# A change to a kernel

A Trainium2 kernel in raw Bass. Each change is traced through the code before it is run; then its result is given, and at the end why.

## The inputs

From the reference program:

~~~python
kernel_name = 'mk_cond_resid_d4_seqx_r4_e2dbf8'
~~~

The reference program's inputs, by name, type and shape:

~~~text
x: float32 [64, 64, 512]
itok_B_1_198: int32 [64]
itok_Bx257_0_4111: int32 [64, 257]
itok_B_37_3939: int32 [64]
itok_B_0_15: int32 [64]
itok_B_0_6: int32 [64]
L0_cond_weights: float32 [200, 64, 64]
L1_cond_Wq: float32 [512, 512]
L1_cond_Wk: float32 [256, 512]
L1_cond_Wv: float32 [256, 512]
L1_cond_Wo: float32 [512, 512]
L1_cond_q_norm_scale: float32 [64]
L1_cond_k_norm_scale: float32 [64]
L1_cond_k_blocks: float32 [4112, 4, 16, 64]
L1_cond_v_blocks: float32 [4112, 4, 16, 64]
L2_cond_W: float32 [16, 512, 512]
L2_cond_b: float32 [16, 512]
L3_cond_W: float32 [512, 512]
L3_cond_A: float32 [8, 16, 512]
L3_cond_Bm: float32 [8, 512, 16]
L3_cond_scalings: float32 [8]
~~~

## The kernel

This version passes the check below. Parts that the changes do not touch are left out, as marked.

~~~python
from contextlib import ExitStack
import concourse.bass as bass
from concourse import mybir
F32 = mybir.dt.float32
I32 = mybir.dt.int32
F32R = mybir.dt.float32r
ALU = mybir.AluOpType
ACT = mybir.ActivationFunctionType
AXX = mybir.AxisListType.X
NB, T, D = 64, 64, 512
PAIRS = NB // 2
P = 128
KC = D // P
H, G, HD = 8, 4, 64
GP = G // 2
BLOCK, NBLK, NPOOL = 16, 257, 4112
WINDOW = 256
SCALE = 256.0 ** -0.5
EPS = 1e-6
SLOTS = 21
SPAN = SLOTS * BLOCK
CH = SPAN // 3
NCH = 3
WSLOTS = 5
NW = NB * WSLOTS
SLOT_MAX = NBLK - SLOTS
A_MAX = (NBLK * BLOCK - T) - BLOCK * SLOT_MAX
MASKW = SPAN + A_MAX
BIG = float(1 << 17)
NEG = -1e30
KVW = 2 * G * HD
E, NA, RANK, S0 = 16, 8, 16, 200
N_CONST = 18
PI = 3.141592653589793
C1, C2 = 6.28125, 0.0019353071795864769
MAGIC = 12582912.0
class Pair:
    def __init__(self, i, par):
        self.i, self.par, self.n = i, par, i * 2 + par
    def move(self, by):
        return Pair(self.i + (self.par + by) // 2, (self.par + by) % 2)
def at(tile, per_tile, i):
    return tile * per_tile + (i + 1)
def wait(eng, sem, value):
    if isinstance(value, int) and value <= 0:
        return
    eng.wait_ge(sem, value)
def wait_all(eng, passed, *pairs):
    for sem, value in pairs:
        wait(eng, sem, value)
    eng.sem_inc(passed, 1)
def exact_products(mm, out, pairs, start, stop):
    todo = [(l, r) for lh, ll, rh, rl in pairs for l, r in ((lh, rh), (lh, rl), (ll, rh))]
    for i, (l, r) in enumerate(todo):
        last = mm(out, l, r, start=start and i == 0, stop=stop and i == len(todo) - 1)
    return last
def build(nc, t, out):
    ctx = ExitStack()
    with ctx:
        def sb(name, shape, dt=F32):
            return ctx.enter_context(nc.sbuf_tensor(name, shape, dt))
        def sem(name):
            return ctx.enter_context(nc.semaphore(name))
        bank = [ctx.enter_context(nc.psum_tensor(f"bank{i}", [P, 512], F32)) for i in range(8)]
        x1_d = nc.dram_tensor("x1_scratch", [PAIRS, P, D], F32).ap()
        qt_d = nc.dram_tensor("qt_scratch", [PAIRS, P, D], F32).ap()
        kv_d = nc.dram_tensor("kv_scratch", [NB * T, KVW], F32).ap()
        tab_d = nc.dram_tensor("tab_scratch", [NB, SLOTS], F32).ap()
        tabw_d = nc.dram_tensor("tabw_scratch", [NB, WSLOTS], F32).ap()
# ... lines 70 to 82 left out
        NWL = KC * D * 2 + KC * P + D
        wlh = sb("wlh", [P, NWL], F32R)
        wll = sb("wll", [P, NWL], F32R)
        def late(tile, which):
            a, n = {"wo": (0, D), "w3": (KC * D, D), "a": (2 * KC * D, P), "b": (2 * KC * D + KC * P, D)}[which]
            k = 1 if which == "b" else KC
            return tile[:, a:a + k * n].rearrange("p (k n) -> p k n", k=k)
# ... lines 90 to 102 left out
        s_idx = sem("indices_ready")
        s_w0i = sem("w0_index_ready")
        s_g = [sem(f"w0_in{i}") for i in range(4)]
        s_arg = sem("angles_ready")
        s_sin = sem("sines_ready")
        s_cond = sem("cond_in")
        s_wqh = sem("wqkv_high")
        s_wq = sem("wqkv_split")
        s_wlh = sem("late_high")
        s_wl = sem("late_split")
        s_xth = sem("x1t_high")
        s_sum = sem("rotation_summed")
        s_rsum = sem("rotation_half")
        s_ri = sem("norm_ready")
        s_xin = sem("x_in")
        s_bd = sem("w0_block_ready")
# ... lines 119 to 123 left out
        s_kvps = sem("kv_done")
        s_qe = sem("q_copied")
        s_kve = sem("kv_copied")
        s_var = sem("variance_ready")
        s_sd = sem("deviation_ready")
        s_rope = sem("rope_step")
        s_qr = sem("rotated_ready")
# ... lines 131 to 134 left out
        s_kvo = sem("kv_out")
        pa = ExitStack()
        with pa:
            def sa(name, shape, dt=F32):
                return pa.enter_context(nc.sbuf_tensor(name, shape, dt))
# ... lines 140 to 147 left out
            X = sa("X", [P, D])
            X1 = sa("X1", [P, D])
            XTH = sa("XTH", [P, KC, P], F32R)
            XTL = sa("XTL", [P, KC, P], F32R)
            QK = sa("QK", [P, H + G, HD])
            SQ = sa("SQ", [P, H + G, HD])
            RT = sa("RT", [P, H + G, HD])
            KVR = sa("KVR", [P, KVW])
            QR = sa("QR", [P, H, HD])
            QT = sa("QT", [P, 2, KC, T])
            ss = sa("ss", [P, H + G])
            var = sa("var", [P, H + G])
            sd = sa("sd", [P, H + G])
            ri = sa("ri", [P, H + G])
# ... lines 162 to 191 left out
            mxi = sa("mxi", [NB, WSLOTS], I32)
            mxf = sa("mxf", [NB, WSLOTS])
            sl21 = sa("sl21", [NB, SLOTS])
            sl5 = sa("sl5", [NB, WSLOTS])
            tabi = sa("tabi", [NB, NBLK], I32)
            tabf = sa("tabf", [NB, NBLK])
            junk = sa("junk", [NB, NBLK])
            tab21 = sa("tab21", [NB, SLOTS])
            tab5 = sa("tab5", [NB, WSLOTS])
            twb = sa("twb", [NB, NW])
            trb = sa("trb", [NB, NB, SLOTS])
            ew = sa("ew", [NB, NW])
            flat = trig[0:NB, :, :, :].rearrange("p a b c -> p (a b c)")
            MR = NB * SLOTS
            mr = [flat[:, i * MR:(i + 1) * MR] for i in range(3)] + [wlr[0:NB, i * MR:(i + 1) * MR] for i in range(2)]
            later = wlr[0:NB, 2 * MR:2 * MR + WSLOTS * NW].rearrange("p (a b) -> p a b", a=WSLOTS)
            has, oldi, newi = (flat[:, 3 * MR + i * SPAN:3 * MR + (i + 1) * SPAN] for i in range(3))
            phys = sa("phys", [NB, SLOTS, BLOCK])
            idi = sa("idi", [2 * 32, NB], I32)
            idf = sa("idf", [2 * 32, NB])
            pe16i = sa("pe16i", [2 * 32, 1], I32)
            pe16 = sa("pe16", [2 * 32, 1])
            adi = sa("adi", [P, NB], I32)
# ... lines 215 to 219 left out
            N_SMALL = 11
            block = pa.enter_context(nc.Block())
            def bodies(eng, body, between={}):
                cuts = sorted({1, PAIRS - 3, PAIRS - 2, PAIRS - 1, PAIRS} | set(between))
                begin = 0
                for cut in cuts:
                    if cut + 1 - begin <= 2:
                        for p in range(begin, cut + 1):
                            body(p)
                    else:
                        with eng.Fori(begin, cut + 1) as p:
                            body(p)
                    begin = cut + 1
                    if cut in between:
                        between[cut]()
            def has_pair(q):
                return not isinstance(q, int) or 0 <= q < PAIRS
            PREP = {}
            @block.vector
            def _(dve):
                n = [0]
                def step(ins, name=None):
                    n[0] += 1
                    ins.then_inc(s_prep, 1)
                    if name:
                        PREP[name] = n[0]
                    dve.wait_ge(s_prep, n[0])
# ... lines 247 to 249 left out
                step(v.tensor_copy(pmf[:, :], pm[:, :]))
                v.tensor_scalar(g0i[:, :], cb[:, :], float(T), pmf[:, 0:1], ALU.mult, ALU.add).then_inc(s_w0i, 1)
                dve.wait_ge(s_small, 16 * N_SMALL)
                step(v.tensor_scalar(pos[:, :], kvb[:, :], pmf[:, 0:1], None, ALU.add))
# ... lines 254 to 256 left out
                def each(ins_of):
                    for k, turn in both:
                        n[0] += 1
                        ins_of(k, turn).then_inc(s_prep, 1)
                    dve.wait_ge(s_prep, n[0])
# ... lines 262 to 266 left out
                each(lambda k, turn: v.tensor_scalar(tr[:, k], tr[:, k], -3.1415925, None, ALU.max))
                v.tensor_scalar(nsc[:, :, :], nsc[:, :, :], 1.0, None, ALU.add).then_inc(s_arg, 1)
                dve.wait_ge(s_arg, 1)
                step(v.tensor_scalar(nscn[:, :, :], nsc[:, :, :], -1.0, None, ALU.mult))
                def tables(a, b):
                    hh = HD // 2
                    for q in range(2):
                        def w(tile, c):
                            return tile[:, q, c:c + hh].unsqueeze(1).to_broadcast([P, b - a, hh])
                        v.tensor_tensor(tab1[:, q, a:b, 0:hh], trk[:, 1, a:b], w(nsc, 0), ALU.mult)
                        v.tensor_tensor(tab1[:, q, a:b, hh:HD], trk[:, 1, a:b], w(nsc, hh), ALU.mult)
                        v.tensor_tensor(tab2[:, q, a:b, 0:hh], trk[:, 0, a:b], w(nsc, 0), ALU.mult)
                        step(v.tensor_tensor(tab2[:, q, a:b, hh:HD], trk[:, 0, a:b], w(nscn, hh), ALU.mult))
                def indices():
                    for i_, f_, j_, g_ in ((kvi, kvf, ti, slot0), (kri, krf, kr2, kr3)):
                        step(v.tensor_copy(f_[:, :], i_[:, :]))
                        yield
                        step(v.tensor_scalar(j_[:, :], f_[:, :], float(1 - WINDOW), 0.0, ALU.add, ALU.max))
                        yield
                        step(v.tensor_scalar(j_[:, :], j_[:, :], 4, None, ALU.arith_shift_right))
                        yield
# ... lines 288 to 323 left out
                    step(v.tensor_copy(mxf[:, :], mxi[:, :]))
                    yield
                    step(v.scalar_tensor_tensor(c80[:, :, :].rearrange("p a b -> p (a b)"), u80[:, :], bcf[:, 0:1],
                                                v80[:, :], ALU.add, ALU.mult))
                    yield
                    dve.wait_ge(s_tabin, 32)
                    dve.wait_ge(s_wq, KC)
                    for i in range(WSLOTS):
                        step(v.tensor_scalar(ew[:, :], twb[:, :], tab5[:, i:i + 1], None, ALU.is_equal))
                        yield
                        step(v.scalar_tensor_tensor(later[:, i, :], f257[:, :], mxf[:, i:i + 1], ew[:, :],
                                                    ALU.is_lt, ALU.mult), "later")
                        yield
# ... lines 337 to 377 left out
                def first(q):
                    dve.wait_ge(s_xin, at(q, 16, 15))
                    dve.wait_ge(s_l0, at(q, 1, 0))
                    wait(dve, s_x1o, 16 * q)
                    wait(dve, s_xtp, q)
                    v.tensor_tensor(X1[:, :], bank[0][:, :], X[:, :], ALU.add).then_inc(s_x1, 1)
                def turned(q):
                    dve.wait_ge(s_xth, at(q, 1, 0))
                    v.tensor_tensor(XTL[:, :, :].rearrange("p a b -> p (a b)"), bank[1][:, :],
                                    XTH[:, :, :].rearrange("p a b -> p (a b)").bitcast(F32),
                                    ALU.subtract).then_inc(s_xt, 1)
                def body(p):
                    if has_pair(p + 1):
                        turned(p + 1)
                    if has_pair(p + 2):
                        first(p + 2)
                    if not has_pair(p):
                        return
                    R = 5
                    pp = bass.ds(p, 1)
                    dve.wait_ge(s_kve, at(p, 1, 0))
                    wait(dve, s_qr, p)
                    v.tensor_reduce(ss[:, :], SQ[:, :, :], AXX, ALU.add).then_inc(s_rope, 1)
                    for q, (a, b) in enumerate(((0, H), (H, H + G))):
                        v.tensor_tensor(RT[:, a:b, :], QK[:, a:b, :],
                                        tab1[:, q, pp, :].to_broadcast([P, b - a, HD]), ALU.mult).then_inc(s_rope, 1)
                    dve.wait_ge(s_rope, at(p, R, 0))
                    v.tensor_scalar(var[:, :], ss[:, :], 1.0 / HD, EPS, ALU.mult, ALU.add).then_inc(s_var, 1)
                    for q, (a, b) in enumerate(((0, H), (H, H + G))):
                        v.tensor_tensor(SQ[:, a:b, :], QK[:, a:b, :],
                                        tab2[:, q, pp, :].to_broadcast([P, b - a, HD]), ALU.mult).then_inc(s_rope, 1)
                    dve.wait_ge(s_rope, at(p, R, R - 1))
                    dve.wait_ge(s_sd, at(p, 1, 0))
                    v.reciprocal(ri[:, :], sd[:, :]).then_inc(s_ri, 1)
                def split(high, low, raw):
                    return v.tensor_tensor(low, raw, high.bitcast(F32), ALU.subtract)
                first(0)
                for k in range(KC):
                    dve.wait_ge(s_wqh, k + 1)
                    split(wqh[:, k, :], wql[:, k, :], wqkv[:, k, :]).then_inc(s_wq, 1)
                turned(0)
                first(1)
# ... lines 420 to 422 left out
                def go_on(n_steps):
                    def run():
                        for _ in range(n_steps):
                            next(work)
                    return run
                def late_low(i):
                    def run():
                        dve.wait_ge(s_wlh, i + 1)
                        part = slice(i * 1024, (i + 1) * 1024)
                        split(wlh[:, part], wll[:, part], wlr[:, part]).then_inc(s_wl, 1)
                        if i == 4:
                            dve.wait_ge(s_wlh, 6)
                            low = slice(32, 32 + E)
                            split(bparts[low, :], bparts[low, :], b2r[low, :]).then_inc(s_wl, 1)
                    return run
# ... lines 438 to 445 left out
            def _(sp):
# ... lines 447 to 461 left out
                ):
                    sp.dma_start(dst, src).then_inc(s_small, 16)
                for k in range(KC):
                    sp.dma_start(wqkv[:, k, :], t["wqkv"][k * P:(k + 1) * P, :]).then_inc(s_wqkv[k], 16)
# ... lines 466 to 469 left out
                def body(p):
                    if has_pair(p + 1):
                        sp.wait_ge(s_x1, at(p + 1, 1, 0))
                        sp.dma_start(x1_d[bass.ds(p + 1, 1)], X1[:, :]).then_inc(s_x1o, 16)
                    if has_pair(p + 2):
                        sp.dma_start(X[:, :], x_v[bass.ds(p + 2, 1)]).then_inc(s_xin, 16)
                    if has_pair(p - 1):
                        sp.wait_ge(s_qr, at(p - 1, 1, 0))
                        sp.dma_start(kvd_v[bass.ds(p - 1, 1)], KVR[:, :]).then_inc(s_kvo, 16)
                        sp.wait_ge(s_qt, at(p - 1, 1, 0))
                        sp.dma_start(qt_d[bass.ds(p - 1, 1)],
                                     QT[:, :, :, :].rearrange("p b c t -> p (b c t)")).then_inc(s_qto, 16)
                def tables_round():
                    sp.wait_ge(s_prep, PREP["tables"])
                    sp.dma_start(tab_d, tab21[:, :]).then_inc(s_tabout, 16)
                    sp.dma_start(tabw_d, tab5[:, :]).then_inc(s_tabout, 16)
                    sp.wait_ge(s_tabout, 32)
                    sp.dma_start(twb[:, :], tabw_d.rearrange("b s -> (b s)").partition_broadcast(NB)
                                 ).then_inc(s_tabin, 16)
                    sp.dma_start(trb[:, :, :].rearrange("p b s -> p (b s)"),
                                 tab_d.rearrange("b s -> (b s)").partition_broadcast(NB)).then_inc(s_tabin, 16)
                def late_weights():
                    sp.wait_ge(s_const, N_CONST)
                    sp.wait_ge(s_lw, 1)
                    for dst, src in (
                        (late(wlr, "wo"), t["woT"].rearrange("(k p) n -> p k n", p=P)),
                        (late(wlr, "w3"), t["w3T"].rearrange("(k p) n -> p k n", p=P)),
                        (late(wlr, "a"), t["aT"].rearrange("(k p) n -> p k n", p=P)),
                        (late(wlr, "b")[:, 0, :], t["bT"]),
                        (b2r[0:E, :], t["b2"]),
                        (b2r[32:32 + E, :], t["b2"]),
                    ):
                        sp.dma_start(dst, src).then_inc(s_wlate, 16)
                bodies(sp, body, {13: tables_round, 23: late_weights})
                sp.wait_ge(s_x1o, 16 * PAIRS)
                sp.wait_ge(s_kvo, 16 * PAIRS)
                sp.wait_ge(s_qto, 16 * PAIRS)
            @block.gpsimd
            def _(pool):
                made = [0]
                def make(ins):
                    made[0] += 1
                    ins.then_inc(s_const, 1)
                    pool.wait_ge(s_const, made[0])
                for tile, step, base, up in ((pm[0:T, :], 0, 0, 1), (pm[T:P, :], 0, 0, 1), (i257[:, :], 1, 0, 0),
                                             (i80i[:, :], 1, 0, 0), (bco[:, :], 0, 1, T), (mxi[:, :], 1, 0, WSLOTS),
# ... lines 516 to 529 left out
                assert made[0] == N_CONST
                pool.wait_ge(s_w0i, 1)
                for q in range(PAIRS):
                    pool.indirect_dma_start(out=g0[:, q, :], out_offset=None, in_=t["w0"],
                                            in_offset=bass.IndirectOffsetOnAxis(ap=g0i[:, q:q + 1], axis=0)
                                            ).then_inc(s_g[q % 4], 16)
                def block_of(q):
                    for half in range(2):
                        rows = slice(half * T, (half + 1) * T)
                        if half == 0:
                            wait_all(pool, s_pass_pool, (s_l0, q))
                        else:
                            wait_all(pool, s_pass_pool, (s_bd, at(q, 2, 0)))
                        nc.gpsimd.tensor_copy(bd[rows, rows], g0[rows, bass.ds(q, 1), :].rearrange("p o c -> p (o c)")
                                              ).then_inc(s_bd, 1)
                for i in range(4):
                    pool.wait_ge(s_g[i], 16 * (PAIRS // 4))
                block_of(0)
                block_of(1)
                def body(p):
                    if has_pair(p + 2):
                        block_of(p + 2)
                    if not has_pair(p):
                        return
                    hh = HD // 2
                    g = nc.gpsimd
                    pool.wait_ge(s_rope, at(p, 5, 4))
                    g.tensor_tensor(RT[:, :, 0:hh], RT[:, :, 0:hh], SQ[:, :, hh:HD], ALU.add).then_inc(s_rsum, 1)
                    pool.wait_ge(s_rsum, at(p, 1, 0))
                    g.tensor_tensor(RT[:, :, hh:HD], RT[:, :, hh:HD], SQ[:, :, 0:hh], ALU.add).then_inc(s_sum, 1)
                    pool.wait_ge(s_sum, at(p, 1, 0))
                    pool.wait_ge(s_ri, at(p, 1, 0))
                    wait(pool, s_qtp, p)
                    wait(pool, s_kvo, 16 * p)
                    g.tensor_tensor(QR[:, :, :], RT[:, 0:H, :], ri[:, 0:H].unsqueeze(2).to_broadcast([P, H, HD]),
                                    ALU.mult)
                    g.tensor_tensor(KVR[:, 0:G * HD].rearrange("p (g d) -> p g d", g=G), RT[:, H:H + G, :],
                                    ri[:, H:H + G].unsqueeze(2).to_broadcast([P, G, HD]),
                                    ALU.mult).then_inc(s_qr, 1)
                bodies(pool, body)
            @block.scalar
            def _(act):
                def copy(dst, src):
                    return nc.scalar.activation(dst, src, ACT.Copy)
                def turned(q):
                    act.wait_ge(s_xtp, at(q, 1, 0))
                    wait(act, s_kvps, q)
                    copy(XTH[:, :, :].rearrange("p a b -> p (a b)"), bank[1][:, :]).then_inc(s_xth, 1)
                for k in range(KC):
                    act.wait_ge(s_wqkv[k], 16)
                    copy(wqh[:, k, :], wqkv[:, k, :]).then_inc(s_wqh, 1)
                turned(0)
                act.wait_ge(s_arg, 1)
                nc.scalar.activation(trk, tr, ACT.Sin).then_inc(s_sin, 1)
                def late_high(i):
                    def run():
                        act.wait_ge(s_wlate, 16 * 7)
                        part = slice(i * 1024, (i + 1) * 1024)
                        copy(wlh[:, part], wlr[:, part]).then_inc(s_wlh, 1)
                        if i == 4:
                            copy(bparts[:, :], b2r[:, :]).then_inc(s_wlh, 1)
                    return run
                def body(p):
                    if has_pair(p):
                        act.wait_ge(s_qps, at(p, 1, 0))
                        wait(act, s_rope, 5 * p)
                        wait(act, s_sum, p)
                        bq = bank[2][:, :].rearrange("p (h d) -> p h d", h=H)
                        copy(QK[:, 0:H, :], bq)
                        nc.scalar.activation(SQ[:, 0:H, :], bq, ACT.Square).then_inc(s_qe, 1)
                    if has_pair(p + 1):
                        turned(p + 1)
                    if has_pair(p):
                        act.wait_ge(s_kvps, at(p, 1, 0))
                        wait(act, s_kvo, 16 * p)
                        bk = bank[3][:, 0:G * HD].rearrange("p (g d) -> p g d", g=G)
                        copy(QK[:, H:H + G, :], bk)
                        nc.scalar.activation(SQ[:, H:H + G, :], bk, ACT.Square)
                        copy(KVR[:, G * HD:KVW], bank[3][:, G * HD:KVW]).then_inc(s_kve, 1)
                    if has_pair(p - 1):
                        wait(act, s_qto, 16 * (p - 1))
                        act.wait_ge(s_qtp, at(p - 1, 1, 0))
                        copy(QT[:, :, :, :].rearrange("p b c t -> p c b t"),
                             bank[4][:, :].rearrange("p (c b t) -> p c b t", c=KC, b=2)).then_inc(s_qt, 1)
                    if has_pair(p):
                        act.wait_ge(s_var, at(p, 1, 0))
                        nc.scalar.activation(sd[:, :], var[:, :], ACT.Sqrt).then_inc(s_sd, 1)
                bodies(act, body, {p: late_high(i) for i, p in enumerate((25, 26, 27, 28, 29))})
            @block.tensor
            def _(pe):
                mm = nc.tensor.matmul
                def counts():
                    pe.wait_ge(s_prep, PREP["later"])
                    for i2 in range(WSLOTS):
                        for i in range(WSLOTS):
                            last = mm(bank[5][0:NB, i2 * BLOCK:(i2 + 1) * BLOCK],
                                      later[:, i, :].rearrange("p (b s) -> p b s", s=WSLOTS)[:, :, i2],
                                      v80[:, i * BLOCK:(i + 1) * BLOCK], start=(i == 0), stop=(i == WSLOTS - 1))
                    last.then_inc(s_cnt, 1)
                def writers():
                    pe.wait_ge(s_prep, PREP["uc"])
                    for m in range(SLOTS):
                        for i in range(WSLOTS):
                            last = mm(bank[6][0:NB, m * BLOCK:(m + 1) * BLOCK],
                                      mr[i].rearrange("p (b s) -> p b s", s=SLOTS)[:, :, m],
                                      uc[:, i, :], start=(i == 0), stop=(i == WSLOTS - 1))
                    last.then_inc(s_lw, 1)
                def turn_indices():
                    pe.wait_ge(s_prep, PREP["idx"])
                    for k, tile in enumerate((oldi, newi)):
                        for c in range(NCH):
                            a = (k * NCH + c) * NB
                            last = nc.tensor.transpose(bank[7][0:CH, a:a + NB], tile[:, c * CH:(c + 1) * CH],
                                                       ident[0:NB, 0:NB])
                    last.then_inc(s_idxT, 1)
                def l0(q):
                    pe.wait_ge(s_xin, at(q, 16, 15))
                    pe.wait_ge(s_bd, at(q, 2, 1))
                    wait(pe, s_x1, q)
                    mm(bank[0][:, :], bd[:, :], X[:, :], start=True, stop=True).then_inc(s_l0, 1)
                def xt(q):
                    pe.wait_ge(s_x1, at(q, 1, 0))
                    wait(pe, s_xt, q)
                    for k in range(KC):
                        last = nc.tensor.transpose(bank[1][:, k * P:(k + 1) * P], X1[:, k * P:(k + 1) * P],
                                                   ident[:, :])
                    last.then_inc(s_xtp, 1)
                def body(p):
                    if has_pair(p):
                        pe.wait_ge(s_xt, at(p, 1, 0))
                        wait(pe, s_qe, p)
                        exact_products(mm, bank[2][:, :], [(XTH[:, k, :], XTL[:, k, :], wqh[:, k, 0:512],
                                                            wql[:, k, 0:512]) for k in range(KC)],
                                       True, True).then_inc(s_qps, 1)
                        wait(pe, s_kve, p)
                        exact_products(mm, bank[3][:, :], [(XTH[:, k, :], XTL[:, k, :], wqh[:, k, 512:1024],
                                                            wql[:, k, 512:1024]) for k in range(KC)],
                                       True, True).then_inc(s_kvps, 1)
                    if has_pair(p + 1):
                        xt(p + 1)
                    if has_pair(p - 1):
                        pe.wait_ge(s_qr, at(p - 1, 1, 0))
                        wait(pe, s_qt, p - 1)
                        for c in range(KC):
                            last = nc.tensor.transpose(bank[4][:, c * P:(c + 1) * P],
                                                       QR[:, 2 * c:2 * c + 2, :].rearrange("p a b -> p (a b)"),
                                                       ident[:, :])
                        last.then_inc(s_qtp, 1)
                    if has_pair(p + 2):
                        l0(p + 2)
                pe.wait_ge(s_const, N_CONST)
                l0(0)
                xt(0)
                l0(1)
                pe.wait_ge(s_wq, KC)
                bodies(pe, body, {19: counts, 22: writers, 26: turn_indices})
        pb = ExitStack()
        with pb:
            def sbt(name, shape, dt=F32):
                return pb.enter_context(nc.sbuf_tensor(name, shape, dt))
            KV = [sbt(f"KV{i}", [CH, NCH, KVW]) for i in range(4)]
            idxs = [sbt(f"idxs{i}", [CH, 2 * NCH], I32) for i in range(4)]
            FM = [sbt(f"FM{i}", [P, SPAN]) for i in range(4)]
            QB = [sbt(f"QB{i}", [P, 2, KC, T]) for i in range(2)]
            KT = [sbt(f"KT{i}", [P, GP, SPAN]) for i in range(2)]
            SM = [sbt(f"SM{i}", [P, SPAN]) for i in range(2)]
            PR = [sbt(f"PR{i}", [P, SPAN]) for i in range(2)]
            PT = [sbt(f"PT{i}", [CH, NCH, P]) for i in range(2)]
            ON = [sbt(f"ON{i}", [P, G, HD]) for i in range(2)]
            OTH = sbt("OTH", [P, KC, 2, T], F32R)
            OTL = sbt("OTL", [P, KC, 2, T], F32R)
# ... lines 701 to 710 left out
            XO = sbt("XO", [P, D])
# ... lines 712 to 714 left out
            OHS = sbt("OHS", [2 * 32, 2, P], F32R)
            XAM = sbt("XAM", [P, 2, T])
            XAH = sbt("XAH", [P, P], F32R)
            XAL = sbt("XAL", [P, P], F32R)
# ... lines 719 to 762 left out
            def bodies(eng, body):
                for n in range(4):
                    body(Pair(n // 2, n % 2), True, n >= 1, n >= 2)
                with eng.Fori(2, PAIRS // 2 - 1) as i:
                    body(Pair(i, 0), True, True, True)
                    body(Pair(i, 1), True, True, True)
                for n in range(PAIRS - 2, PAIRS + 2):
                    body(Pair(n // 2, n % 2), n < PAIRS, n <= PAIRS, True)
            def last_pair(pr):
                return isinstance(pr.n, int) and pr.n == PAIRS - 1
            @block.gpsimd
            def _(pool):
                def body(pr, attention, dense, adapted):
                    if not attention:
                        return
                    p = pr.n
                    for b in range(2):
                        k = 2 * pr.par + b
                        used = 8 * (p - 2) + 4 * (b + 1)
                        n = p * 2 + b
                        m0 = pool.value_load(moff[0:1, bass.ds(n, 1)], min_val=0, max_val=A_MAX)
                        wait_all(pool, s_pass_pool, (s_new[k], 16 * NCH * pr.i))
                        nc.gpsimd.tensor_copy(idxs[k][:, :], idxT[:, :, bass.ds(n, 1)].rearrange("p a o -> p (a o)")
                                              ).then_inc(s_reg[k], 1)
                        wait_all(pool, s_pass_pool, (s_mx, used))
                        nc.gpsimd.tensor_copy(FM[k][:, :], mask[:, bass.ds(m0, SPAN)]).then_inc(s_reg[k], 1)
                        wait_all(pool, s_pass_pool, (s_pv, used), (s_reg[k], at(pr.i, 2, 0)))
                        for c in range(NCH):
                            pool.indirect_dma_start(
                                out=KV[k][:, c, :], out_offset=None, in_=t["pool"],
                                in_offset=bass.IndirectOffsetOnAxis(ap=idxs[k][:, c:c + 1], axis=0),
                                bounds_check=NPOOL * BLOCK - 1, oob_is_err=False).then_inc(s_old[k], 16)
                        wait_all(pool, s_pass_pool, (s_old[k], at(pr.i, 16 * NCH, 16 * NCH - 1)))
                        for c in range(NCH):
                            pool.indirect_dma_start(
                                out=KV[k][:, c, :], out_offset=None, in_=kv_d,
                                in_offset=bass.IndirectOffsetOnAxis(ap=idxs[k][:, NCH + c:NCH + c + 1], axis=0),
                                bounds_check=NB * T - 1, oob_is_err=False).then_inc(s_new[k], 16)
                bodies(pool, body)
            @block.sync
            def _(sp):
                def queries(pr):
                    wait(sp, s_s, 8 * (pr.n - 1))
                    sp.dma_start(QB[pr.par][:, :, :, :].rearrange("p b c t -> p (b c t)"),
                                 qt_d[bass.ds(pr.n, 1)]).then_inc(s_qin[pr.par], 16)
                def store(q):
                    sp.wait_ge(s_xo, at(q, 1, 0))
                    sp.dma_start(out_v[bass.ds(q, 1)], XO[:, :]).then_inc(s_ost, 16)
                queries(Pair(0, 0))
                def body(pr, attention, dense, adapted):
                    p = pr.n
                    def weights(b):
                        e = sp.value_load(eid[0:1, bass.ds(p * 2 + b, 1)], min_val=0, max_val=E - 1)
                        wait(sp, s_w2l[b], KC * p)
                        sp.dma_start(W2[b][:, :], w2_v[bass.ds(e, 1)]).then_inc(s_w2in[b], 16)
                    if attention:
                        weights(0)
                    if adapted:
                        store(p - 2)
                    if not attention:
                        return
                    wait(sp, s_x2, p)
                    sp.dma_start(XB1[:, :], x1_d[bass.ds(p, 1)]).then_inc(s_x1in, 16)
                    if not last_pair(pr):
                        queries(pr.move(1))
                    weights(1)
                bodies(sp, body)
                sp.wait_ge(s_ost, 16 * PAIRS)
            @block.scalar
            def _(act):
                def copy(dst, src):
                    return nc.scalar.activation(dst, src, ACT.Copy)
                def keys(pr, b, gp):
                    act.wait_ge(s_ktp, at(pr.n, 4, 2 * b + gp))
                    copy(KT[b][:, gp, :], bank[4][:, 0:SPAN]).then_inc(s_kt, 1)
                def exp(p, u):
                    act.wait_ge(s_m, at(p, 8, u))
                    wait(act, s_ptp, p * 8 + u - 1)
                    nc.scalar.activation(PR[u % 2][:, :], SM[u % 2][:, :], ACT.Exp, bias=nb[:, u:u + 1],
                                         scale=SCALE, accum_out=rs[:, u:u + 1]).then_inc(s_e, 1)
                def probs(p, u):
                    act.wait_ge(s_ptp, at(p, 8, u))
                    wait(act, s_pv, p * 8 + u - 1)
                    copy(PT[u % 2][:, :, :].rearrange("p c t -> p (c t)"),
                         bank[2 + u % 2][0:CH, 0:NCH * P]).then_inc(s_pt, 1)
                def heads(p, b):
                    act.wait_ge(s_otp, at(p, 2, b))
                    copy(OTH[:, :, b, :], bank[4][:, 0:256].rearrange("p (c t) -> p c t", c=KC)).then_inc(s_oth, 1)
                def high(q, b, k):
                    if k == 0:
                        act.wait_ge(s_w2in[b], at(q, 16, 15))
                        wait(act, s_l2, 2 * q - 1 + b)
                    part = slice(k * D, (k + 1) * D)
                    copy(W2H[b][:, part], W2[b][:, part]).then_inc(s_w2h[b], 1)
                def body(pr, attention, dense, adapted):
                    p, q, r = pr.n, pr.n - 1, pr.n - 2
                    if attention:
                        exp(p, 0)
                    if dense:
                        probs(q, 7)
                    if adapted:
                        act.wait_ge(s_x3p, at(r, 1, 0))
                        copy(XTH3[:, :, :].rearrange("p k t -> p (k t)"), bank[7][:, :]).then_inc(s_xt3h, 1)
                    if attention:
                        exp(p, 1)
                        probs(p, 0)
                        keys(pr, 1, 0)
                        exp(p, 2)
                        probs(p, 1)
                    if dense:
                        heads(q, 1)
                        high(q, 1, 0)
                    if attention:
                        exp(p, 3)
                        probs(p, 2)
                    if dense:
                        high(q, 1, 1)
                        high(q, 1, 2)
                    if attention:
                        keys(pr, 1, 1)
                        exp(p, 4)
                        probs(p, 3)
                    if dense:
                        act.wait_ge(s_x2p, at(q, 1, 0))
                        copy(XT2[:, :, :, 0, :], bank[7][:, :].rearrange("p (k b t) -> p k b t", b=2, t=T)
                             ).then_inc(s_xt2h, 1)
                    if attention:
                        exp(p, 5)
                        probs(p, 4)
                    if dense:
                        high(q, 1, 3)
                    if attention:
                        if not last_pair(pr):
                            keys(pr.move(1), 0, 0)
                        exp(p, 6)
                        probs(p, 5)
                        heads(p, 0)
                        for k in range(KC):
                            high(p, 0, k)
                        exp(p, 7)
                        probs(p, 6)
                        if not last_pair(pr):
                            keys(pr.move(1), 0, 1)
# ... lines 906 to 913 left out
                def low(dst, exact, high):
                    return v.tensor_tensor(dst, exact, high.bitcast(F32), ALU.subtract)
                def masked(pr, u):
                    p, k = pr.n, 2 * pr.par + u // 4
                    wait_all(dve, s_pass_dve, (s_reg[k], at(pr.i, 2, 1)), (s_e, p * 8 + u - 1), (s_s, at(p, 8, u)))
                    v.tensor_tensor_reduce(out=SM[u % 2][:, :], in0=bank[u % 2][:, 0:SPAN], in1=FM[k][:, :],
                                           scale=1.0, scalar=-3e38, op0=ALU.add, op1=ALU.max,
                                           accum_out=mx[:, u:u + 1]).then_inc(s_mx, 1)
                    dve.wait_ge(s_mx, at(p, 8, u))
                    v.tensor_scalar(nb[:, u:u + 1], mx[:, u:u + 1], -SCALE, None, ALU.mult).then_inc(s_m, 1)
                def norm(p, b):
                    dve.wait_ge(s_e, at(p, 8, 4 * b + 3))
                    v.reciprocal(rinv[:, 4 * b:4 * b + 4], rs[:, 4 * b:4 * b + 4]).then_inc(s_rinv, 1)
                    dve.wait_ge(s_pv, at(p, 8, 4 * b + 3))
                    dve.wait_ge(s_rinv, at(p, 2, b))
                    v.tensor_tensor(ON[b][:, :, :], bank[5][:, 0:256].rearrange("p (g d) -> p g d", g=G),
                                    rinv[:, 4 * b:4 * b + 4].unsqueeze(2).to_broadcast([P, G, HD]),
                                    ALU.mult).then_inc(s_on, 1)
                def heads(p, b):
                    dve.wait_ge(s_oth, at(p, 2, b))
                    low(OTL[:, :, b, :], bank[4][:, 0:256].rearrange("p (c t) -> p c t", c=KC),
                        OTH[:, :, b, :]).then_inc(s_ot, 1)
                def lowest(q, b, k):
                    dve.wait_ge(s_w2h[b], at(q, KC, k))
                    part = slice(k * D, (k + 1) * D)
                    low(W2L[b][:, part], W2[b][:, part], W2H[b][:, part]).then_inc(s_w2l[b], 1)
                def x3(q, b):
                    rows = slice(b * T, (b + 1) * T)
                    dve.wait_ge(s_l2, at(q, 2, b))
                    v.tensor_tensor(XB3[rows, :], L2BANK[b][0:T, :], XB2[rows, :], ALU.add).then_inc(s_x3a, 1)
                    dve.wait_ge(s_x3a, at(q, 2, b))
                    v.tensor_tensor(XB3[rows, :], L2BANK[b][T:P, :], XB3[rows, :], ALU.add).then_inc(s_x3, 1)
# ... lines 946 to 1020 left out
                def turn_x(tile, s_done):
                    for k in range(KC):
                        last = nc.tensor.transpose(bank[7][:, k * P:(k + 1) * P], tile[:, k * P:(k + 1) * P],
                                                   ident[:, :])
                    last.then_inc(s_done, 1)
                def keys(pr, b, gp):
                    k = 2 * pr.par + b
                    if gp == 0:
                        pe.wait_ge(s_new[k], at(pr.i, 16 * NCH, 16 * NCH - 1))
                    for c in range(NCH):
                        last = nc.tensor.transpose(bank[4][:, c * CH:(c + 1) * CH],
                                                   KV[k][:, c, gp * P:(gp + 1) * P], ident[0:CH, 0:CH])
                    last.then_inc(s_ktp, 1)
                def scores(pr, u):
                    p, b, g = pr.n, u // 4, u % 4
                    gp, g2 = g // 2, g % 2
                    rows = slice(g2 * HD, (g2 + 1) * HD)
                    if u == 0:
                        pe.wait_ge(s_qin[pr.par], at(pr.i, 16, 15))
                    if g2 == 0:
                        pe.wait_ge(s_kt, at(p, 4, 2 * b + gp))
                    wait(pe, s_mx, p * 8 + u - 1)
                    mm(bank[u % 2][:, 0:SPAN],
                       QB[pr.par][rows, b, 2 * gp:2 * gp + 2, :].rearrange("p c t -> p (c t)"),
                       KT[b][rows, gp, :], start=True, stop=True).then_inc(s_s, 1)
                def turn(p, u):
                    pe.wait_ge(s_e, at(p, 8, u))
                    wait(pe, s_pt, p * 8 + u - 1)
                    for c in range(NCH):
                        last = nc.tensor.transpose(bank[2 + u % 2][0:CH, c * P:(c + 1) * P],
                                                   PR[u % 2][:, c * CH:(c + 1) * CH], ident[:, :])
                    last.then_inc(s_ptp, 1)
                def values(pr, u):
                    p, b, g = pr.n, u // 4, u % 4
                    pe.wait_ge(s_pt, at(p, 8, u))
                    if g == 0:
                        wait(pe, s_on, 2 * p + b)
                    for c in range(NCH):
                        last = mm(bank[5][:, g * HD:(g + 1) * HD], PT[u % 2][:, c, :],
                                  KV[2 * pr.par + b][:, c, (G + g) * HD:(G + g + 1) * HD],
                                  start=(c == 0), stop=(c == NCH - 1))
                    last.then_inc(s_pv, 1)
                def heads(p, b):
                    pe.wait_ge(s_on, at(p, 2, b))
                    for gp in range(GP):
                        last = nc.tensor.transpose(bank[4][:, gp * P:(gp + 1) * P],
                                                   ON[b][:, 2 * gp:2 * gp + 2, :].rearrange("p g d -> p (g d)"),
                                                   ident[:, :])
                    last.then_inc(s_otp, 1)
                def output(q):
                    pe.wait_ge(s_ot, at(q, 2, 1))
                    wait(pe, s_xo, q)
                    tok = [x[:, :, :, :].rearrange("p c b t -> p c (b t)") for x in (OTH, OTL)]
                    exact_products(mm, bank[6][:, :], [(tok[0][:, c, :], tok[1][:, c, :], wo_h[:, c, :], wo_l[:, c, :])
                                                       for c in range(KC)], True, True).then_inc(s_o, 1)
                def expert(q, b):
                    pe.wait_ge(s_oh, at(q, 2, 1))
                    pe.wait_ge(s_xt2, at(q, 1, 0))
                    mm(L2BANK[b][:, :], OHS[:, b, :], bparts[:, :], start=True, stop=False)
                    for k in range(KC):
                        pe.wait_ge(s_w2l[b], at(q, KC, k))
                        for i, w in enumerate((W2H[b], W2L[b])):
                            last = mm(L2BANK[b][:, :], XT2[:, k, b, :, :].rearrange("p h t -> p (h t)"),
                                      w[:, k * D:(k + 1) * D], start=False, stop=(k == KC - 1 and i == 1))
                    last.then_inc(s_l2, 1)
                x3t = [(XTH3[:, k, :], XTL3[:, k, :]) for k in range(KC)]
                def dense3(a, b, start):
                    exact_products(mm, bank[6][:, :], [(*x3t[k], w3_h[:, k, :], w3_l[:, k, :]) for k in range(a, b)],
                                   start, False)
# ... lines 1090 to 1170 left out
def kernel(**inputs):
# ... lines 1172 to 1175 left out
    cond, tab, kv = a["itok_B_1_198"], a["itok_Bx257_0_4111"], a["itok_B_37_3939"]
# ... lines 1177 to 1180 left out
    def rows(pool):
        return pool.transpose(0, 2, 1, 3).reshape(NPOOL * BLOCK, G * HD)
# ... lines 1183 to 1207 left out
    t = {k: nc.dram_tensor(f"in_{k}", v.shape, mybir.dt.from_np(v.dtype), kind="ExternalInput").ap()
         for k, v in arrays.items()}
    out = nc.dram_tensor("out_dram", (NB * T, D), F32, kind="ExternalOutput").ap()
# ... lines 1211 to 1214 left out
~~~

## The check

Each version is built for the chip and then run in the instruction-level simulator with its race detector on. The run must end, and the outputs must be finite and agree with the reference within bounds. A version can fail by a data race, a semaphore race, a deadlock, NaN or inf, wrong values, a read of memory that it has not written, or a refusal by the build. The simulator fills memory that was never written with NaN and refuses most reads of bytes that still belong to an earlier tile. The race detector takes semaphore waits and drains, with what follows from them, as order. Queue order serves between TensorE's matmuls and transposes, except in the row-tile case below; on another engine it does not order a compute instruction's write after an earlier compute instruction's read, whatever the distance. It also counts as data races, when nothing orders them, two engines on one PSUM bank and 32-partition quadrant, reads included; two matmuls from different row tiles of one tiling mode into one bank and quadrant; and two Pool instructions in which different Q7 cores both read or both write the same 16 partitions, the cores being counted from each operand's start partition. A wait on an engine's compute instruction covers its earlier compute instructions. Most reads of SBUF or PSUM bytes last written under another tensor's name are refused, padding included.

## Change 1, to the kernel above

~~~diff
--- before.py
+++ after.py
@@ -106,6 +106,7 @@
         s_arg = sem("angles_ready")
         s_sin = sem("sines_ready")
         s_cond = sem("cond_in")
+        s_ve = sem("values_out_of_psum")
         s_wqh = sem("wqkv_high")
         s_wq = sem("wqkv_split")
         s_wlh = sem("late_high")
@@ -152,6 +153,7 @@
             QK = sa("QK", [P, H + G, HD])
             SQ = sa("SQ", [P, H + G, HD])
             RT = sa("RT", [P, H + G, HD])
+            SW = sa("SW", [P, H + G, HD])
             KVR = sa("KVR", [P, KVW])
             QR = sa("QR", [P, H, HD])
             QT = sa("QT", [P, 2, KC, T])
@@ -195,16 +197,17 @@
             sl5 = sa("sl5", [NB, WSLOTS])
             tabi = sa("tabi", [NB, NBLK], I32)
             tabf = sa("tabf", [NB, NBLK])
-            junk = sa("junk", [NB, NBLK])
             tab21 = sa("tab21", [NB, SLOTS])
             tab5 = sa("tab5", [NB, WSLOTS])
             twb = sa("twb", [NB, NW])
             trb = sa("trb", [NB, NB, SLOTS])
-            ew = sa("ew", [NB, NW])
             flat = trig[0:NB, :, :, :].rearrange("p a b c -> p (a b c)")
             MR = NB * SLOTS
             mr = [flat[:, i * MR:(i + 1) * MR] for i in range(3)] + [wlr[0:NB, i * MR:(i + 1) * MR] for i in range(2)]
             later = wlr[0:NB, 2 * MR:2 * MR + WSLOTS * NW].rearrange("p (a b) -> p a b", a=WSLOTS)
+            LATER_END = 2 * MR + WSLOTS * NW
+            junk = wlr[0:NB, LATER_END:LATER_END + NBLK]
+            ew = wlr[0:NB, LATER_END + NBLK:LATER_END + NBLK + NW]
             has, oldi, newi = (flat[:, 3 * MR + i * SPAN:3 * MR + (i + 1) * SPAN] for i in range(3))
             phys = sa("phys", [NB, SLOTS, BLOCK])
             idi = sa("idi", [2 * 32, NB], I32)
@@ -278,6 +281,7 @@
                         v.tensor_tensor(tab2[:, q, a:b, 0:hh], trk[:, 0, a:b], w(nsc, 0), ALU.mult)
                         step(v.tensor_tensor(tab2[:, q, a:b, hh:HD], trk[:, 0, a:b], w(nscn, hh), ALU.mult))
                 def indices():
+                    dve.wait_ge(s_wq, KC)
                     for i_, f_, j_, g_ in ((kvi, kvf, ti, slot0), (kri, krf, kr2, kr3)):
                         step(v.tensor_copy(f_[:, :], i_[:, :]))
                         yield
@@ -327,7 +331,6 @@
                                                 v80[:, :], ALU.add, ALU.mult))
                     yield
                     dve.wait_ge(s_tabin, 32)
-                    dve.wait_ge(s_wq, KC)
                     for i in range(WSLOTS):
                         step(v.tensor_scalar(ew[:, :], twb[:, :], tab5[:, i:i + 1], None, ALU.is_equal))
                         yield
@@ -386,27 +389,32 @@
                     v.tensor_tensor(XTL[:, :, :].rearrange("p a b -> p (a b)"), bank[1][:, :],
                                     XTH[:, :, :].rearrange("p a b -> p (a b)").bitcast(F32),
                                     ALU.subtract).then_inc(s_xt, 1)
+                R = 5
+                def rotated(p, a, b, q, which):
+                    dst, tab = ((RT, tab1), (SW, tab2))[which - 1]
+                    v.tensor_tensor(dst[:, a:b, :], QK[:, a:b, :],
+                                    tab[:, q, bass.ds(p, 1), :].to_broadcast([P, b - a, HD]),
+                                    ALU.mult).then_inc(s_rope, 1)
                 def body(p):
+                    if has_pair(p):
+                        dve.wait_ge(s_qe, at(p, 1, 0))
+                        wait(dve, s_sum, p)
+                        rotated(p, 0, H, 0, 2)
+                        wait(dve, s_qr, p)
+                        rotated(p, 0, H, 0, 1)
                     if has_pair(p + 1):
                         turned(p + 1)
+                    if not has_pair(p):
+                        return
+                    dve.wait_ge(s_kve, at(p, 1, 0))
+                    rotated(p, H, H + G, 1, 1)
+                    rotated(p, H, H + G, 1, 2)
+                    dve.wait_ge(s_kve, at(p, 1, 0))
+                    v.tensor_reduce(ss[:, :], SQ[:, :, :], AXX, ALU.add).then_inc(s_rope, 1)
+                    dve.wait_ge(s_rope, at(p, R, R - 1))
+                    v.tensor_scalar(var[:, :], ss[:, :], 1.0 / HD, EPS, ALU.mult, ALU.add).then_inc(s_var, 1)
                     if has_pair(p + 2):
                         first(p + 2)
-                    if not has_pair(p):
-                        return
-                    R = 5
-                    pp = bass.ds(p, 1)
-                    dve.wait_ge(s_kve, at(p, 1, 0))
-                    wait(dve, s_qr, p)
-                    v.tensor_reduce(ss[:, :], SQ[:, :, :], AXX, ALU.add).then_inc(s_rope, 1)
-                    for q, (a, b) in enumerate(((0, H), (H, H + G))):
-                        v.tensor_tensor(RT[:, a:b, :], QK[:, a:b, :],
-                                        tab1[:, q, pp, :].to_broadcast([P, b - a, HD]), ALU.mult).then_inc(s_rope, 1)
-                    dve.wait_ge(s_rope, at(p, R, 0))
-                    v.tensor_scalar(var[:, :], ss[:, :], 1.0 / HD, EPS, ALU.mult, ALU.add).then_inc(s_var, 1)
-                    for q, (a, b) in enumerate(((0, H), (H, H + G))):
-                        v.tensor_tensor(SQ[:, a:b, :], QK[:, a:b, :],
-                                        tab2[:, q, pp, :].to_broadcast([P, b - a, HD]), ALU.mult).then_inc(s_rope, 1)
-                    dve.wait_ge(s_rope, at(p, R, R - 1))
                     dve.wait_ge(s_sd, at(p, 1, 0))
                     v.reciprocal(ri[:, :], sd[:, :]).then_inc(s_ri, 1)
                 def split(high, low, raw):
@@ -475,6 +483,7 @@
                         sp.dma_start(X[:, :], x_v[bass.ds(p + 2, 1)]).then_inc(s_xin, 16)
                     if has_pair(p - 1):
                         sp.wait_ge(s_qr, at(p - 1, 1, 0))
+                        sp.wait_ge(s_ve, at(p - 1, 1, 0))
                         sp.dma_start(kvd_v[bass.ds(p - 1, 1)], KVR[:, :]).then_inc(s_kvo, 16)
                         sp.wait_ge(s_qt, at(p - 1, 1, 0))
                         sp.dma_start(qt_d[bass.ds(p - 1, 1)],
@@ -553,10 +562,10 @@
                         return
                     hh = HD // 2
                     g = nc.gpsimd
-                    pool.wait_ge(s_rope, at(p, 5, 4))
-                    g.tensor_tensor(RT[:, :, 0:hh], RT[:, :, 0:hh], SQ[:, :, hh:HD], ALU.add).then_inc(s_rsum, 1)
+                    pool.wait_ge(s_rope, at(p, 5, 3))
+                    g.tensor_tensor(RT[:, :, 0:hh], RT[:, :, 0:hh], SW[:, :, hh:HD], ALU.add).then_inc(s_rsum, 1)
                     pool.wait_ge(s_rsum, at(p, 1, 0))
-                    g.tensor_tensor(RT[:, :, hh:HD], RT[:, :, hh:HD], SQ[:, :, 0:hh], ALU.add).then_inc(s_sum, 1)
+                    g.tensor_tensor(RT[:, :, hh:HD], RT[:, :, hh:HD], SW[:, :, 0:hh], ALU.add).then_inc(s_sum, 1)
                     pool.wait_ge(s_sum, at(p, 1, 0))
                     pool.wait_ge(s_ri, at(p, 1, 0))
                     wait(pool, s_qtp, p)
@@ -593,19 +602,15 @@
                     if has_pair(p):
                         act.wait_ge(s_qps, at(p, 1, 0))
                         wait(act, s_rope, 5 * p)
-                        wait(act, s_sum, p)
                         bq = bank[2][:, :].rearrange("p (h d) -> p h d", h=H)
                         copy(QK[:, 0:H, :], bq)
                         nc.scalar.activation(SQ[:, 0:H, :], bq, ACT.Square).then_inc(s_qe, 1)
+                        act.wait_ge(s_kvps, at(p, 1, 0))
+                        bk = bank[3][:, 0:G * HD].rearrange("p (g d) -> p g d", g=G)
+                        copy(QK[:, H:H + G, :], bk)
+                        nc.scalar.activation(SQ[:, H:H + G, :], bk, ACT.Square).then_inc(s_kve, 1)
                     if has_pair(p + 1):
                         turned(p + 1)
-                    if has_pair(p):
-                        act.wait_ge(s_kvps, at(p, 1, 0))
-                        wait(act, s_kvo, 16 * p)
-                        bk = bank[3][:, 0:G * HD].rearrange("p (g d) -> p g d", g=G)
-                        copy(QK[:, H:H + G, :], bk)
-                        nc.scalar.activation(SQ[:, H:H + G, :], bk, ACT.Square)
-                        copy(KVR[:, G * HD:KVW], bank[3][:, G * HD:KVW]).then_inc(s_kve, 1)
                     if has_pair(p - 1):
                         wait(act, s_qto, 16 * (p - 1))
                         act.wait_ge(s_qtp, at(p - 1, 1, 0))
@@ -614,6 +619,8 @@
                     if has_pair(p):
                         act.wait_ge(s_var, at(p, 1, 0))
                         nc.scalar.activation(sd[:, :], var[:, :], ACT.Sqrt).then_inc(s_sd, 1)
+                        wait(act, s_kvo, 16 * p)
+                        copy(KVR[:, G * HD:KVW], bank[3][:, G * HD:KVW]).then_inc(s_ve, 1)
                 bodies(act, body, {p: late_high(i) for i, p in enumerate((25, 26, 27, 28, 29))})
             @block.tensor
             def _(pe):
@@ -661,12 +668,14 @@
                         exact_products(mm, bank[2][:, :], [(XTH[:, k, :], XTL[:, k, :], wqh[:, k, 0:512],
                                                             wql[:, k, 0:512]) for k in range(KC)],
                                        True, True).then_inc(s_qps, 1)
-                        wait(pe, s_kve, p)
+                        wait(pe, s_ve, p)
                         exact_products(mm, bank[3][:, :], [(XTH[:, k, :], XTL[:, k, :], wqh[:, k, 512:1024],
                                                             wql[:, k, 512:1024]) for k in range(KC)],
                                        True, True).then_inc(s_kvps, 1)
                     if has_pair(p + 1):
                         xt(p + 1)
+                    if has_pair(p + 2):
+                        l0(p + 2)
                     if has_pair(p - 1):
                         pe.wait_ge(s_qr, at(p - 1, 1, 0))
                         wait(pe, s_qt, p - 1)
@@ -675,8 +684,6 @@
                                                        QR[:, 2 * c:2 * c + 2, :].rearrange("p a b -> p (a b)"),
                                                        ident[:, :])
                         last.then_inc(s_qtp, 1)
-                    if has_pair(p + 2):
-                        l0(p + 2)
                 pe.wait_ge(s_const, N_CONST)
                 l0(0)
                 xt(0)
~~~

### Trace

1. The hunks, in order.
- New semaphore `s_ve`; new SBUF tensor `SW` [128, 12, 64] fp32.
- `junk` and `ew` stop being tensors and become views of `wlr[0:NB]` behind `later`.
- `dve.wait_ge(s_wq, KC)` moves from the `later` loop to the head of `indices`.
- DVE `body`: the `tab2` products go to `SW`; the query products move ahead of `turned(p + 1)`; the reduce is now the fifth `s_rope` increment; `first(p + 2)` moves behind `var`.
- SP: the `KVR` store also waits on `s_ve`.
- Pool: waits on `s_rope` at 5p+4 and reads `SW`.
- ACT: `wait(act, s_sum, p)` is dropped; the key copies from `bank[3]` move up and carry `s_kve`; the value copy into `KVR` moves last and carries `s_ve`.
- PE: the `bank[3]` group waits on `s_ve`; `l0(p + 2)` moves ahead of the `bank[4]` transposes.

2. Space and views. `SW` adds 12·64·4 = 3072 bytes. `junk` (257·4 = 1028) and `ew` (320·4 = 1280) leave, so the net is under 1 KiB; the total cannot be formed. MR = 64·21 = 1344, LATER_END = 2688 + 1600 = 4288, `junk` is 4288:4545, `ew` is 4545:4865. `late_low` slices `wlr` up to 5·1024 = 5120 = NWL, so both fit. `ew` is written by `is_equal` before its read in the same loop trip. The declaration of `wlr` and the uses of `junk` are left out. `late_weights` overwrites `wlr` only after `s_lw`, which `writers` raises after `PREP["uc"]`; the `ew` steps belong to `PREP["later"]`. The head-of-`indices` wait on `s_wq` is already met, since the four splits precede it on DVE, and it orders the `wlr` writes after those splits.

3. Does the new order deadlock? Trip 0: PE has `s_xt` = 1 from `turned(0)`, raises `s_qps` = 1 and `s_kvps` = 1 (`s_ve` wait of 0 skipped), and runs `xt(1)` since `first(1)` gave `s_x1` = 2. `l0(2)` needs `s_xin` ≥ 48 (SP body 0, after `s_x1` ≥ 2), `s_bd` ≥ 6 (Pool `block_of(2)`, after `s_l0` ≥ 2) and `s_x1` ≥ 2. All are met. ACT raises `s_qe`, `s_kve`, `s_xth` = 2. DVE runs five `s_rope` steps, `var`, then `first(2)`, needing `s_l0` ≥ 3, `s_x1o` ≥ 32, `s_xtp` ≥ 2, all met. Trip 15: PE waits `s_ve` ≥ 15, which ACT body 14 raises after `s_kvo` ≥ 16·14. That store is pair 13, in SP body 14, behind `s_x1` ≥ 16 (DVE body 13), `s_qr` ≥ 14 and `s_ve` ≥ 14. `l0(17)` needs SP body 15 to load `X` after `s_x1` ≥ 17 (DVE body 14), and Pool body 15 to be reached, which needs `s_qtp` ≥ 14 from PE body 14. Trip 32 runs only the p−1 parts; `s_ve` reaches 32 in ACT body 31. Every wait points backwards, so no cycle forms.

4. `QK` and `SQ`. ACT writes them after `wait(act, s_rope, 5 * p)`. All DVE readers of pair p−1, four products and the reduce, are within those 5p increments. Pool no longer reads `SQ`, so the dropped `s_sum` wait guarded nothing that remains. DVE reads `QK[:, 0:H]` after `s_qe` ≥ p+1 and the rest, and `SQ`, after `s_kve` ≥ p+1; each increment follows the copies on ACT.

5. `SW` and `RT`. `SW[:, 0:8]` and `SW[:, 8:12]` are written in increments 5p+1 and 5p+4; `RT` in 5p+2 and 5p+3. Pool waits at(p, 5, 3) = 5p+4, covering all four, so `SW` is fully written before its first read at p = 0. The next overwrite of `SW` follows `wait(dve, s_sum, p)`, the last Pool reader; that of `RT` follows `wait(dve, s_qr, p)`. `var` waits at(p, 5, 4) = 5p+5, the reduce. The rewrite of `ri` follows `s_qr` ≥ p earlier in the body; the rewrite of `sd` follows `s_var` ≥ p+1, which covers the earlier reciprocal. These close.

6. `bank[3]` and `KVR`. PE rewrites `bank[3]` after `s_ve` ≥ p, the last ACT read of pair p−1. ACT writes `KVR[:, 256:512]` after `s_kvo` ≥ 16p; SP stores after `s_qr` and `s_ve`. The next `s_kvo` DMA needs `s_ve` ≥ p+1, and `s_qr` ≥ p+1 from Pool after its own `s_kvo` wait, so each wait has one meaning.

7. `bank[0]`, `bd`, `X`, `X1`. `l0(q)` keeps `wait(pe, s_x1, q)`, so DVE has read `bank[0]`. `first(q)` keeps `s_xtp` ≥ q and `s_x1o` ≥ 16q. SP reloads `X` after `s_x1` ≥ p+2, which follows `s_l0` ≥ p+2. The moves leave these intact.

8. `XTL` and `XTH`. PE reads both in the `bank[2]` and `bank[3]` groups of pair p. ACT `turned(p+1)` has `wait(act, s_kvps, q)`; DVE `turned(p+1)` waits on `s_xth` ≥ p+2, which follows it. `bank[1]` is rewritten after `wait(pe, s_xt, q)`. Closed.

9. `QT`: is the ACT copy ordered after the store of the previous content? `wait(act, s_qto, 16 * (p - 1))` is unchanged and covers pairs up to p−2; the store of pair p−1 needs `s_qt` ≥ p from this copy. Closed. `QR` keeps `s_qtp` ≥ p on Pool, and `bank[4]` keeps `s_qt` ≥ p−1 on PE.

10. `tab1` and `tab2`: the moved products read row p earlier in the body. The calls of `tables` are in left-out lines and write rows between bodies or before them. Each `step` ends with a DVE self-wait, so a read within body p still follows any call placed before body p.

11. `ss` and `var` on DVE. The reduce of trip p+1 overwrites `ss`, last read by the `var` instruction of trip p. DVE waits on `s_sd` ≥ p+1, which ACT raises after `s_var` ≥ p+1, so that read is complete. The same wait orders the next write of `var` after the Sqrt read.

12. Two engines wait on `s_qe`, and DVE alone on `s_kve`. `s_qe` p+2 needs `s_rope` ≥ 5(p+1), after DVE's wait on p+1, and needs `s_qps`, after PE's wait. `s_kve` is likewise held by `s_rope`. All come from one in-order engine by single steps, so each threshold is met by one fixed instruction.

13. Pool against DVE in SBUF. Pool updates `RT` and reads `SW` from 5p+4 while DVE's reduce reads `SQ`: different tensors. The Pool operands all start at partition 0 with 128 partitions, so each core keeps its own 16.

14. Weighing. No printed line leaves an access unordered or a wait unmet. The riskiest new access on the printed lines is PE's rewrite of `bank[3]` against the late value copy, closed by `wait(pe, s_ve, p)`. Next is the reuse of `wlr` for `junk` and `ew`, closed by `sp.wait_ge(s_lw, 1)` behind. The rotation values are the same products and sums as before, held in `SW`. The forecast is a pass, with residual doubt in SBUF space and the left-out uses of `junk`.

Verdict before the run: it passes the check (chance of passing: 80 in 100).

### Result

The version failed with a data race.

~~~text
RaceCondition: Serialization hazard (Pool instruction with Q7 core 0 reading SBUF partitions 64-79 then Pool instruction with Q7 core 4 reading SBUF partitions 64-79): the earlier instruction is Pool instruction #61 and engine Pool is only synchronized with Pool instructions through #60 when the current instruction issues; two Q7 cores both reading, or both writing, the same 16 SBUF partitions at the same time can corrupt data and hang the Pool engine (seen on trn2 hardware). Make the Pool engine wait for the earlier instruction's completion before it issues the current one.
Earlier instruction:
I-1277 :  PL TensorCopy out=[dt.float32@bd_set+8256:[[128, 64], [1, 64]]] in=[dt.float32@g0_set+131200:[[2048, 64], [1, 64]]]  update:S[w0_block_ready]++1
Current instruction:
I-1279 :  PL TensorTensor wait:S[rope_step]>=4 out=[dt.float32@RT_set:[[768, 128], [64, 12], [1, 32]]] in=[dt.float32@RT_set:[[768, 128], [64, 12], [1, 32]], dt.float32@SW_set+32:[[768, 128], [64, 12], [1, 32]]] op=AluOpType.add  update:S[rotation_half]++1
~~~

## Trying a fix

At p = 0, wait 5p+4 = 4, Pool #61, the second-half `tensor_copy` of `block_of(2)`, reads `g0` from partition 64, so core 0 has 64-79. The first `RT` add starts at partition 0, so core 4 reads 64-79. Pool is known complete only through #60. Before the change, `s_rope` >= 5 came from DVE after `first(2)`, whose `s_l0` >= 3 follows PE's `s_bd` >= 6, both halves. Moving `first(p + 2)` behind the five `s_rope` steps set the fault off by removing that chain. The add needs a Pool wait for the second half: `s_bd` >= 2(p+2)+2. Placed after `block_of(p + 2)`, it keeps the new DVE order. Other printed block copies are chained by `s_l0` or the first half's `s_bd`.

~~~diff
--- before.py
+++ after.py
@@ -559,4 +559,5 @@
                     if has_pair(p + 2):
                         block_of(p + 2)
+                        pool.wait_ge(s_bd, at(p + 2, 2, 1))
                     if not has_pair(p):
                         return
~~~

The wait names the second copy's own increment, 2(p+2)+2, so every copy is complete before the add issues. Pairs 30 and 31 have no new block and inherit the wait of body 29. Pool alone raises `s_bd`, and the next increment follows the wait, so no cycle or ambiguous count arises. No memory is added. The remaining risk is a later fault of the reordering, or one in left-out uses of `junk`, that this stop hid; a pass is likelier. Chance of passing: 87 in 100.

The patched version passed the check.

The pass confirms that a completion wait on the second block copy cures the fault, and that no later fault hid behind that stop in this check; the patched version was not run on a chip. All it gives up is overlap between that copy and the first add, which is the hazard itself. The change's new order stays whole. The same wait directly before the add, under the same condition, would serve too.

## Why change 1 failed

The rule comes from the message and the check: Pool's cores are counted from each operand's start partition, and two cores both reading, or both writing, the same 16 partitions need a completion wait or an explicit drain between them. The passing kernel has the same neighbours, protected by DVE's `first(p + 2)`. Without it, `s_kve` still brings `s_bd` ≥ 2p+4, and Pool's own wait inside `block_of` brings 2p+5, but the second copy raises 2p+6. The Trainium skill, "GPSIMD Engine Reference", agrees that consecutive Pool instructions are no barrier between cores.

The trace in hindsight. Step 13 went wrong: "The Pool operands all start at partition 0 with 128 partitions, so each core keeps its own 16." Only the `tensor_tensor` lines were looked at, and not the `half == 1` copy of `block_of(p + 2)` just ahead of them in Pool's `body`. `block_of` itself waits on `s_bd` between its two halves; the halves share no partitions, but that wait also orders the second half after the 128-partition multiplies of the body before.

Step 7 said of the moved `first` and `l0`, "The moves leave these intact". That holds for the buffers it listed, but it checked only their own waits, not what Pool's wait on `s_rope` inherited from the old place of `first(p + 2)`. Step 14's "No printed line leaves an access unordered" is therefore false. The counts in steps 2, 3 and 5 recount correctly. The residual doubt of step 14, SBUF space and the left-out uses of `junk`, did not turn into a failure: the patched version keeps both and passed.

To carry over. When a block with waits is moved behind a semaphore increment, list what the waiters on that increment used to inherit through it, including order between their own instructions. On Pool, check each instruction against every earlier one that is not yet known to be complete, and not only its neighbour. Where their operands start at different partitions, so that different cores would both read, or both write, the same 16 partitions, there must be a wait or an explicit drain that covers the earlier one's completion, even if both only read.
